# A change to a kernel

A Trainium2 kernel in raw Bass. Each change is traced through the code before it is run; then its result is given, and at the end why.

## The inputs

From the reference program:

~~~python
kernel_name = 'mk_cond_seq_d4_seqx_r4_36b2bd'
~~~

The reference program's inputs, by name, type and shape:

~~~text
x: float32 [64, 64, 256]
cond_256: float32 [64, 64]
L0_cond_norm_w: float32 [256, 64]
L0_cond_up_w: float32 [2048, 256]
L0_cond_down_w: float32 [256, 1024]
L1_cond_attn_gamma_w: float32 [256, 64]
L1_cond_attn_beta_w: float32 [256, 64]
L1_cond_W_q: float32 [256, 256]
L1_cond_W_k: float32 [256, 256]
L1_cond_W_v: float32 [256, 256]
L1_cond_W_o: float32 [256, 256]
L1_cond_attn_alpha_w: float32 [256, 64]
L1_cond_ffn_gamma_w: float32 [256, 64]
L1_cond_ffn_beta_w: float32 [256, 64]
L1_cond_gate_w: float32 [1024, 256]
L1_cond_hidden_w: float32 [1024, 256]
L1_cond_out_w: float32 [256, 1024]
L1_cond_out_b: float32 [256]
L1_cond_ffn_alpha_w: float32 [256, 64]
L2_cond_weight: float32 [256]
L2_cond_bias: float32 [256]
L2_cond_lin_w: float32 [256, 64]
L2_cond_lin_b: float32 [256]
L3_cond_Wd: float32 [128, 256]
L3_cond_bd: float32 [128]
L3_cond_Wu: float32 [256, 128]
L3_cond_bu: float32 [256]
L3_cond_Wdd: float32 [32768, 64]
L3_cond_bdd: float32 [32768]
L3_cond_Wdu: float32 [32768, 64]
L3_cond_bdu: float32 [32768]
~~~

## The kernel

This version passes the check below. Parts that the changes do not touch are left out, as marked.

~~~python
from contextlib import ExitStack
import numpy as np
import concourse.bass as bass
from concourse import mybir
F32 = mybir.dt.float32
F32R = mybir.dt.float32r
BF16 = mybir.dt.bfloat16
I32 = mybir.dt.int32
ALU = mybir.AluOpType
ACT = mybir.ActivationFunctionType
AX = mybir.AxisListType
P = 128
NB, L, D = 64, 64, 256
C = 64
FF = 1024
BN = 128
DC = D // P
FC = FF // P
# ... lines 19 to 24 left out
C_NORM, C_AG, C_AB, C_AA, C_FG, C_FB, C_FA, C_LIN = range(8)
def wait(eng, sem, value):
    if isinstance(value, int) and value <= 0:
        return
    eng.wait_ge(sem, value)
def exists(index, count):
    return not isinstance(index, int) or 0 <= index < count
def at(index, size=1):
# ... lines 33 to 35 left out
def of_parity(n, odd):
    return (n - odd) // 2 + 1
def pipeline(eng, before, blocks, after, body, peeled=2, once=None):
    for n in range(-before, 2):
        body(n, n % 2)
    if once:
        once()
    with eng.Fori(1, (blocks - peeled) // 2) as pair:
        for odd in range(2):
            body(pair * 2 + odd, odd)
    for n in range(blocks - peeled, blocks + after):
        body(n, n % 2)
# ... lines 48 to 52 left out
def build(nc, x, cond_t, cond_w, vectors, masks, w_up, w_down, w_attn, w_ffn, w_hyper, w_base, out):
# ... lines 54 to 56 left out
    with ExitStack() as whole:
        def sem(name):
            return whole.enter_context(nc.semaphore(name))
# ... lines 60 to 69 left out
        CT = sbuf(whole, "CT", [P, 8, DC, NB])
# ... lines 71 to 78 left out
        base = sbuf(whole, "base", [P, 2, D])
# ... lines 80 to 84 left out
        rsqrt_step = sem("rsqrt_step")
# ... lines 86 to 124 left out
        small_in, vec_in, cond2_in, base_ld = sem("small_in"), sem("vec_in"), sem("cond2_in"), sem("base_ld")
        x_in = [sem(f"x_in{i}") for i in range(4)]
        up_ld = [sem(f"up_ld{i}") for i in range(4)]
        down_ld, attn_ld = sem("down_ld"), sem("attn_ld")
        s_zero, s_ident, s_ones, s_step = sem("s_zero"), sem("s_ident"), sem("s_ones"), sem("s_step")
        s_ct, s_abs, s_wsum, s_sq, s_sqd, s_hi, s_tanh = (
            sem("s_ct"), sem("s_abs"), sem("s_wsum"), sem("s_sq"), sem("s_sqd"), sem("s_hi"), sem("s_tanh"))
# ... lines 132 to 134 left out
        wb_made = sem("wb_made")
        with nc.Block() as block:
            @block.sync
            def _(sp):
                def load_x(g):
                    sp.dma_start(X[:, g * XG:(g + 1) * XG, :], x_tiles[:, g * XG:(g + 1) * XG, :]).then_inc(x_in[g], 16)
                def load_up(g):
                    cols = slice(g * FF // 2, (g + 1) * FF // 2)
                    sp.dma_start(up_in[:, :, cols], w_up[:, :, cols]).then_inc(up_ld[g], 16)
                sp.dma_start(cond_in[:, :], cond_t).then_inc(small_in, 16)
                sp.dma_start(condw_in[:, :], cond_w).then_inc(small_in, 16)
# ... lines 146 to 148 left out
                sp.dma_start(down_in[:, :], w_down).then_inc(down_ld, 16)
# ... lines 150 to 152 left out
            def _(pool):
# ... lines 154 to 158 left out
                pool.affine_select(out=ident[:, :], in_=ident[:, :], compare_op=ALU.not_equal, fill=1.0,
                                   base=0, pattern=[[-1, P]], channel_multiplier=1).then_inc(s_ident, 1)
# ... lines 161 to 169 left out
            def _(act):
# ... lines 171 to 181 left out
                for step, g in enumerate((0, 2, 1, 3)):
# ... lines 183 to 185 left out
                    if step == 1:
                        act.wait_ge(vec_in, 32)
                        act.wait_ge(s_ct, 1)
                        for c in range(DC):
                            act.activation(CT[:, C_LIN, c], ct_ps[:, C_LIN, c], ACT.Tanh, bias=lin_b[:, c:c + 1]).then_inc(s_tanh, 1)
# ... lines 191 to 225 left out
        with ExitStack() as s:
            xn = sbuf(s, "a_xn", [P, 4, D])
            h = sbuf(s, "a_h", [P, DC, 512])
            h_hi = sbuf(s, "a_h_hi", [P, 2, DC, 512], F32R)
            h_lo = sbuf(s, "a_h_lo", [P, 2, DC, 512], F32R)
# ... lines 231 to 249 left out
            xn_ready, norm_turned, h_made, hi_made, lo_made = (
                sem("a_xn_ready"), sem("a_norm_turned"), sem("a_h_made"), sem("a_hi_made"), sem("a_lo_made"))
            up_done, gelu_done, prod_done, absmax_done, small_done, quant_done = (
                sem("a_up_done"), sem("a_gelu_done"), sem("a_prod_done"), sem("a_absmax_done"),
                sem("a_small_done"), sem("a_quant_done"))
            round_done, q_turned, qt_made, down_done, resid_done, sq_done = (
                sem("a_round_done"), sem("a_q_turned"), sem("a_qt_made"), sem("a_down_done"), sem("a_resid_done"), sem("a_sq_done"))
            hy_ld = [sem(f"a_hy_ld{i}") for i in range(2)]
            hy_st = [sem(f"a_hy_st{i}") for i in range(2)]
            hy_hi_made, hy_lo_made, hy_done, hy_ev_act, hy_ev_dve = (
                sem("a_hy_hi_made"), sem("a_hy_lo_made"), sem("a_hy_done"), sem("a_hy_ev_act"), sem("a_hy_ev_dve"))
            BLOCKS = TILES // 4
            with nc.Block() as block:
                @block.sync
                def _(sp):
                    sp.dma_start(attn_in[:, :], w_attn).then_inc(attn_ld, 16)
                    sp.dma_start(base_in[:, :, :], w_base).then_inc(base_ld, 16)
                    def load(T, r):
                        wait(sp, hy_lo_made, T - 1)
                        sp.dma_start(hy_in[:, r], w_hyper[:, at(T * 1024, 1024)]).then_inc(hy_ld[r], 16)
                    def body(n, odd):
                        for t in range(4):
# ... lines 272 to 274 left out
                            if exists(T - 3, TILES):
                                wait(sp, hy_ev_act, T - 2)
                                wait(sp, hy_ev_dve, T - 2)
# ... lines 278 to 280 left out
                    for i in range(2):
                        sp.wait_ge(hy_st[i], 16 * TILES // 2)
                @block.gpsimd
                def _(pool):
                    def body(n, odd):
                        for t in range(4):
                            T = n * 4 + t
                            if exists(T, TILES):
                                pool.wait_ge(hy_hi_made, T + 1)
                                wait(pool, hy_done, 2 * (T - 1))
                                pool.tensor_tensor(hy_lo[:, t % 2], hy_in[:, t % 2], hy_hi[:, t % 2].bitcast(F32),
                                                   ALU.subtract).then_inc(hy_lo_made, 1)
                            if t == 2 and exists(n + 1, BLOCKS):
                                wait(pool, hi_made, n + 2)
                                pool.tensor_tensor(h_lo[:, 1 - odd], h[:, :, :], h_hi[:, 1 - odd].bitcast(F32),
                                                   ALU.subtract).then_inc(lo_made, 1)
# ... lines 297 to 303 left out
                def _(act):
                    def body(n, odd):
                        for t in range(4):
# ... lines 307 to 320 left out
                            if exists(T - 1, TILES):
                                act.wait_ge(hy_done, 2 * (T - 1) + 1)
                                if exists(T - 3, TILES):
                                    act.wait_ge(hy_st[(t + 1) % 2], ((n * 4 + t - 1 - (t + 1) % 2) // 2 if isinstance(n, int)
# ... lines 325 to 331 left out
                            if t == 2 and exists(n + 1, BLOCKS):
                                wait(act, h_made, n + 2)
                                wait(act, up_done, 8 * n)
                                wait(act, lo_made, n)
                                act.activation(h_hi[:, 1 - odd], h[:, :, :], ACT.Identity).then_inc(hi_made, 1)
# ... lines 337 to 354 left out
                def _(dve):
                    def body(n, odd):
                        for t in range(4):
# ... lines 358 to 370 left out
                            if t == 1 and exists(n + 1, BLOCKS):
                                dve.wait_ge(norm_turned, n + 2)
                                wait(dve, lo_made, n + 1)
# ... lines 374 to 378 left out
                                ins.then_inc(h_made, 1)
                            if exists(T - 2, TILES):
                                wait(dve, down_done, T - 1)
                                dve.scalar_tensor_tensor(out=X[:, at(T - 2)], in0=y_ps[:, 0:D].unsqueeze(1),
                                                         scalar=y_scale[:, (t + 2) % 4:(t + 2) % 4 + 1], in1=X[:, at(T - 2)],
                                                         op0=ALU.mult, op1=ALU.add).then_inc(resid_done, 1)
# ... lines 385 to 390 left out
                            if exists(T - 1, TILES):
                                dve.wait_ge(hy_done, 2 * (T - 1) + 2)
                                if exists(T - 3, TILES):
                                    dve.wait_ge(hy_st[(t + 1) % 2], ((n * 4 + t - 1 - (t + 1) % 2) // 2 if isinstance(n, int)
# ... lines 395 to 397 left out
                            if exists(T, TILES):
# ... lines 399 to 407 left out
                                dve.tensor_scalar(rounded[:, :], prod[:, r], q_inv[:, r:r + 1], MAGIC,
                                                  ALU.mult, ALU.add).then_inc(round_done, 1)
                                dve.wait_ge(round_done, T + 1)
                                dve.tensor_scalar(quant[:, r], rounded[:, :], MAGIC, None, ALU.subtract).then_inc(quant_done, 1)
                            if isinstance(n, int) and n == 0 and t < 3:
                                dve.wait_ge(x_in[t + 1], 16)
                                dve.wait_ge(s_sqd, 4 * (t + 1))
                                for i in range(4):
                                    tile = (t + 1) * XG + 2 * i + 1
                                    dve.tensor_tensor_reduce(out=square_v[:, i], in0=X[:, tile], in1=X[:, tile], scale=1.0,
                                                             scalar=0.0, op0=ALU.mult, op1=ALU.add,
                                                             accum_out=sumsq[:, tile:tile + 1]).then_inc(s_sqd, 1)
                            if isinstance(n, int) and n == 0 and t == 3:
# ... lines 421 to 423 left out
                            if isinstance(n, int) and n == BLOCKS - 1 and t == 2:
# ... lines 425 to 430 left out
                    def quantise_down_weights():
                        dve.wait_ge(down_ld, 16)
                        dve.tensor_reduce(abs_sum[:, :], down_in[:, :], AX.X, ALU.add,
# ... lines 434 to 437 left out
                        step(dve.tensor_scalar(down_in[:, :], down_in[:, :], w_rec[:, 0:1], MAGIC, ALU.mult, ALU.add))
                        step(dve.tensor_scalar(down_in[:, :], down_in[:, :], MAGIC, 1.0, ALU.subtract, ALU.min))
                        step(dve.tensor_scalar(wd_q[:, :, :].rearrange("p a b -> p (a b)"), down_in[:, :], -1.0, None, ALU.max))
                    def finish_tables():
                        for c in range(DC):
                            step(dve.tensor_scalar(CT[:, C_LIN, c], CT[:, C_LIN, c], l2_b[:, c:c + 1], l2_w[:, c:c + 1], ALU.add, ALU.mult))
                            step(dve.tensor_scalar(CT[:, C_LIN, c], CT[:, C_LIN, c], l2_b[:, c:c + 1], None, ALU.add))
                        step(dve.tensor_tensor(l2_w2[:, :], l2_w, l2_w, ALU.mult))
                        dve.wait_ge(base_ld, 16)
                        for i in range(2):
                            step(dve.scalar_tensor_tensor(out=base[:, i], in0=base_in[:, 2 * i + 1], scalar=0.1,
                                                          in1=base_in[:, 2 * i], op0=ALU.mult, op1=ALU.add))
                    pipeline(dve, 1, BLOCKS, 1, body, once=finish_tables)
                @block.tensor
                def _(pe):
                    def up(T, n, odd, t, half):
                        wait(pe, prod_done, 2 * T - 1 + half)
                        if t == 0 and half == 0:
                            wait(pe, hi_made, n + 1)
                            wait(pe, lo_made, n + 1)
                        tok = slice(t * P, (t + 1) * P)
                        for which in range(2):
                            cols = slice(which * FF + half * 512, which * FF + half * 512 + 512)
                            for c in range(DC):
                                ins = three_pass(pe, u_ps[:, 2 * half + which],
                                                 (h_hi[:, odd, c, tok], h_lo[:, odd, c, tok]),
# ... lines 464 to 474 left out
                    def body(n, odd):
                        for t in range(4):
                            T = n * 4 + t
                            if isinstance(n, int) and n == 0 and t == 0:
# ... lines 479 to 483 left out
                            if exists(T - 2, TILES):
                                wait(pe, qt_made, T - 1)
                                wait(pe, resid_done, T - 2)
                                if isinstance(n, int) and T == 2:
                                    pe.wait_ge(s_step, W_DOWN_STEPS)
                                for f in range(FC):
                                    ins = pe.matmul(y_ps[:, 0:D], q_t[:, t % 2, f], wd_q[:, f],
                                                    start=(f == 0), stop=(f == FC - 1))
# ... lines 492 to 502 left out
                            if exists(T - 1, TILES):
                                wait(pe, quant_done, T)
                                wait(pe, qt_made, T - 1)
                                wait(pe, h_made, n + (2 if t >= 1 else 1)) if not isinstance(n, int) else \
                                    wait(pe, h_made, min(BLOCKS, n + (2 if t >= 1 else 1)))
                                for f in range(FC):
# ... lines 509 to 512 left out
                    pipeline(pe, 1, BLOCKS, 1, body)
# ... lines 514 to 519 left out
        with ExitStack() as s:
            TOK = 256
            SEQ = TOK // L
            BLOCKS = NB // SEQ
            xn = sbuf(s, "b_xn", [P, 2, D])
            h = sbuf(s, "b_h", [P, DC, TOK])
            h_hi = sbuf(s, "b_h_hi", [P, 2, DC, TOK], F32R)
            h_lo = sbuf(s, "b_h_lo", [P, 2, DC, TOK], F32R)
            q_hi = sbuf(s, "b_q_hi", [P, 2, DC * SEQ, 2, L], F32R)
            q_lo = sbuf(s, "b_q_lo", [P, 2, DC * SEQ, 2, L], F32R)
            k_hi = sbuf(s, "b_k_hi", [P, DC * SEQ, L], F32R)
            k_lo = sbuf(s, "b_k_lo", [P, DC * SEQ, L], F32R)
            km_hi = sbuf(s, "b_km_hi", [P, 2, 4, DC * SEQ, L], F32R)
            km_lo = sbuf(s, "b_km_lo", [P, 2, 4, DC * SEQ, L], F32R)
            v_raw = sbuf(s, "b_v_raw", [P, 2, D])
            v_bd = sbuf(s, "b_v_bd", [P, 2, SEQ, 2, 17, 8])
# ... lines 536 to 554 left out
            xn_ready, norm_turned, hg_made, h_made, hi_made, lo_made = (
                sem("b_xn_ready"), sem("b_norm_turned"), sem("b_hg_made"), sem("b_h_made"), sem("b_hi_made"), sem("b_lo_made"))
            q_done, k_done, v_done = sem("b_q_done"), sem("b_k_done"), sem("b_v_done")
            q_hi_made, q_lo_made, k_hi_made, k_lo_made = sem("b_q_hi_made"), sem("b_q_lo_made"), sem("b_k_hi_made"), sem("b_k_lo_made")
            v_made = sem("b_v_made")
            km_in = [sem(f"b_km_in{i}") for i in range(2)]
            KM = 8 * 16
            score_done, max_done, shift_done, exp_done = sem("b_score_done"), sem("b_max_done"), sem("b_shift_done"), sem("b_exp_done")
            p_turned, pt_made, pv_done, recip_done, on_made = (
                sem("b_p_turned"), sem("b_pt_made"), sem("b_pv_done"), sem("b_recip_done"), sem("b_on_made"))
# ... lines 565 to 578 stand in the diff
                            wait(sp, wc_made_lo, n - 1)
                            sp.dma_start(wc_in[:, odd], w_ffn[:, at(n * PIECE, PIECE)]).then_inc(wc_ld[odd], 16)
                        if exists(n + 1, BLOCKS):
                            for part, made, masked in ((k_hi, k_hi_made, km_hi), (k_lo, k_lo_made, km_lo)):
                                wait(sp, made, n + 2)
                                for j in range(4):
                                    rows = slice(32 * j, 32 * (j + 1))
                                    sp.dma_start(masked[rows, nxt, j].rearrange("p a b -> p (a b)").bitcast(F32),
                                                 part[rows, :, :].rearrange("p a b -> p (a b)").bitcast(F32)).then_inc(km_in[nxt], 16)
                            wait(sp, v_made, n + 2)
                            for half in range(2):
                                for j in range(2):
                                    sp.dma_start(v_bd[j * L:(j + 1) * L, nxt, half:SEQ:2, j, 0:16].rearrange("p i a b -> p i (a b)"),
                                                 v_raw[half * L:(half + 1) * L, :, j * P:(j + 1) * P]).then_inc(v_in[nxt], 16)
                    pipeline(sp, 1, BLOCKS, 0, body)
# ... lines 594 to 605 stand in the diff
                            h4 = h[:, :, :].rearrange("p c (b l) -> p c b l", l=L)
                            wait(pool, hg_made, n + 3)
                            pool.tensor_tensor(h4, h4, CT[:, C_AB, :, seqs].unsqueeze(3).to_broadcast([P, DC, SEQ, L]),
                                               ALU.add).then_inc(h_made, 1)
                            wait(pool, hi_made, n + 3)
                            pool.tensor_tensor(h_lo[:, odd], h[:, :, :], h_hi[:, odd].bitcast(F32),
                                               ALU.subtract).then_inc(lo_made, 1)
                        if exists(n, BLOCKS):
# ... lines 614 to 620 stand in the diff
                    def body(n, odd):
                        nxt = 1 - odd
                        for b in range(SEQ):
                            B = n * SEQ + b
                            if exists(B - 4, NB):
                                wait(act, o_turned, B - 3)
                                if b == 0:
                                    wait(act, proj_done, n - 2)
                                act.activation(o_hi[:, nxt, :, b * L:(b + 1) * L], ot_ps[:, 0:P].rearrange("p (a l) -> p a l", l=L),
# ... lines 630 to 646 left out
                            if b == 0 and exists(n + 1, BLOCKS):
                                wait(act, k_done, n + 2)
                                wait(act, km_in[odd], of_parity(n, odd) * KM)
                                act.activation(k_hi[:, :, :].rearrange("p a b -> p (a b)"), g_ps[1][:, :], ACT.Identity).then_inc(k_hi_made, 1)
                            if b == 1 and exists(n + 1, BLOCKS):
                                wait(act, q_done, n + 2)
                                wait(act, score_done, 4 * n)
                                for half in range(2):
                                    ins = act.activation(q_hi[:, nxt, :, half], g_ps[0][:, :].rearrange("p (a t) -> p a t", t=L),
                                                         ACT.Identity, scale=mask[:, half:half + 1])
                                ins.then_inc(q_hi_made, 1)
                            if b == 2 and exists(n + 2, BLOCKS):
                                wait(act, h_made, n + 3)
                                wait(act, v_done, n + 1)
                                wait(act, lo_made, n + 1)
                                act.activation(h_hi[:, odd], h[:, :, :], ACT.Identity).then_inc(hi_made, 1)
                            if b == 2 and exists(n + 1, BLOCKS):
                                wait(act, v_done, n + 2)
                                wait(act, v_in[odd], of_parity(n, odd) * VM)
# ... lines 666 to 673 left out
                            if b == 3 and exists(n, BLOCKS):
                                wait(act, wc_ld[odd], of_parity(n, odd) * 16)
                                act.activation(wc_hi[:, at(n * PIECE, PIECE)], wc_in[:, odd], ACT.Identity).then_inc(wc_made_hi, 1)
                    def late_ready():
                        act.wait_ge(rsqrt_step, 4 * RSQRT_STEPS)
                    pipeline(act, 3, BLOCKS, 2, body, peeled=4, once=late_ready)
                @block.vector
                def _(dve):
                    def body(n, odd):
                        nxt = 1 - odd
                        for b in range(SEQ):
                            B = n * SEQ + b
                            if b == 1 and exists(n + 2, BLOCKS):
                                wait(dve, norm_turned, n + 3)
                                wait(dve, lo_made, n + 2)
                                dve.tensor_tensor(h[:, :, :].rearrange("p c (b l) -> p c b l", l=L),
                                                  tr_ps[:, :].rearrange("p (c b l) -> p c b l", c=DC, l=L),
                                                  CT[:, C_AG, :, at((n + 2) * SEQ, SEQ)].unsqueeze(3).to_broadcast([P, DC, SEQ, L]),
                                                  ALU.mult).then_inc(hg_made, 1)
# ... lines 693 to 697 left out
                            if exists(B - 4, NB):
                                wait(dve, o_hi_made, B - 3)
                                dve.tensor_tensor(o_lo[:, nxt, :, b * L:(b + 1) * L], ot_ps[:, 0:P].rearrange("p (a l) -> p a l", l=L),
                                                  o_hi[:, nxt, :, b * L:(b + 1) * L].bitcast(F32), ALU.subtract).then_inc(o_lo_made, 1)
                            if exists(B, NB):
                                wait(dve, exp_done, B - 1)
                                wait(dve, max_done, B + 1)
                                dve.tensor_tensor(shifted[:, b % 2], scores, s_max[:, b % 2].unsqueeze(2).to_broadcast([P, 8, L]),
                                                  ALU.subtract).then_inc(shift_done, 1)
                            if b == 1 and exists(n + 1, BLOCKS):
                                wait(dve, k_hi_made, n + 2)
                                wait(dve, km_in[odd], of_parity(n, odd) * KM)
                                dve.tensor_tensor(k_lo[:, :, :].rearrange("p a b -> p (a b)"), g_ps[1][:, :],
                                                  k_hi[:, :, :].rearrange("p a b -> p (a b)").bitcast(F32), ALU.subtract).then_inc(k_lo_made, 1)
                            if b >= 2 and exists(n + 1, BLOCKS):
                                half = b - 2
                                wait(dve, q_hi_made, n + 2)
                                dve.scalar_tensor_tensor(out=q_lo[:, nxt, :, half], in0=g_ps[0][:, :].rearrange("p (a t) -> p a t", t=L),
                                                         scalar=mask[:, half:half + 1], in1=q_hi[:, nxt, :, half].bitcast(F32),
                                                         op0=ALU.mult, op1=ALU.subtract).then_inc(q_lo_made, 1)
# ... lines 718 to 722 left out
                            if b == 0 and exists(n - 2, BLOCKS):
                                wait(dve, proj_done, n - 1)
                                wait(dve, y_turned, n - 2)
                                dve.tensor_tensor(y_t[:, :, :].rearrange("p c (b l) -> p c b l", l=L),
                                                  tr_ps[:, :].rearrange("p (c b l) -> p c b l", c=DC, l=L),
                                                  CT[:, C_AA, :, at((n - 2) * SEQ, SEQ)].unsqueeze(3).to_broadcast([P, DC, SEQ, L]),
                                                  ALU.mult).then_inc(yt_made, 1)
                            if exists(B - 2, NB):
                                wait(dve, o_turned, B - 3)
                                wait(dve, recip_done, B - 1)
                                dve.tensor_tensor(o_norm[:, b % 2], sums[:, :, 0:16],
                                                  recip[:, b % 2].unsqueeze(2).to_broadcast([P, 8, 16]), ALU.mult).then_inc(on_made, 1)
                            if b == 2 and exists(n - 2, BLOCKS):
# ... lines 736 to 746 stand in the diff
                    def project(n, odd, which, bank):
                        for o in range(DC):
                            for c in range(DC):
                                ins = three_pass(pe, g_ps[bank][:, o * TOK:(o + 1) * TOK],
                                                 (wb_hi[:, which, c, o * P:(o + 1) * P], wb_lo[:, which, c, o * P:(o + 1) * P]),
                                                 (h_hi[:, odd, c], h_lo[:, odd, c]), c == 0, c == DC - 1)
                        return ins
                    def body(n, odd):
                        nxt = 1 - odd
                        for b in range(SEQ):
                            B = n * SEQ + b
                            if exists(B, NB):
                                if b == 0:
                                    wait(pe, q_lo_made, 2 * n + 2)
                                    wait(pe, km_in[odd], of_parity(n, odd) * KM)
                                wait(pe, shift_done, B - 1)
                                for c in range(DC):
                                    ins = three_pass(pe, s_ps[b % 2][:, c * 256:(c + 1) * 256],
                                                     [m[:, odd, c * SEQ + b].rearrange("p a b -> p (a b)") for m in (q_hi, q_lo)],
                                                     [m[:, odd, :, c * SEQ + b] for m in (km_hi, km_lo)], True, True)
                                ins.then_inc(score_done, 1)
                            if exists(B - 2, NB):
                                wait(pe, pt_made, B - 1)
                                m_odd = odd if b >= 2 else nxt
                                if b == 2:
                                    wait(pe, v_in[odd], of_parity(n, odd) * VM)
# ... lines 773 to 787 left out
                            if exists(n + 1, BLOCKS):
                                if b == 0:
                                    wait(pe, hi_made, n + 2)
                                    wait(pe, lo_made, n + 2)
                                    wait(pe, v_made, n + 1)
                                    project(n + 1, nxt, 1, 1).then_inc(k_done, 1)
                                elif b == 1:
                                    wait(pe, q_lo_made, 2 * n + 2)
                                    project(n + 1, nxt, 0, 0).then_inc(q_done, 1)
                                elif b == 2:
                                    wait(pe, k_lo_made, n + 2)
                                    for i in range(2):
                                        for c in range(DC):
                                            tok = slice(i * P, (i + 1) * P)
                                            ins = three_pass(pe, g_ps[1][:, i * D:(i + 1) * D], (h_hi[:, nxt, c, tok], h_lo[:, nxt, c, tok]),
# ... lines 803 to 815 left out
                            if b == 1 and exists(n - 2, BLOCKS):
                                wait(pe, yt_made, n - 1)
                                if exists(n + 2, BLOCKS):
                                    wait(pe, hg_made, n + 3)
# ... lines 820 to 823 left out
                            if b == 3 and exists(n - 1, BLOCKS):
# ... lines 825 to 827 left out
                                for o in range(DC):
                                    for half in range(2):
                                        ins = three_pass(pe, tr_ps[:, o * TOK:(o + 1) * TOK],
                                                         (wb_hi[:, 3, half, o * P:(o + 1) * P], wb_lo[:, 3, half, o * P:(o + 1) * P]),
                                                         (o_hi[:, nxt, half], o_lo[:, nxt, half]), half == 0, half == 1)
                                ins.then_inc(proj_done, 1)
                    pipeline(pe, 2, BLOCKS, 2, body)
        if DEBUG == "B":
            scope_bc.close()
            return return_after_a(nc, X, out_tiles, whole)
        scope_cd = ExitStack()
        wd = sbuf(scope_cd, "d_wd", [P, 2, 8, D])
        wu = sbuf(scope_cd, "d_wu", [P, 2, 8, D])
        wd_ld, wu_ld = ([sem(f"d_{w}_ld{i}") for i in range(2)] for w in ("wd", "wu"))
# ... lines 842 to 847 stand in the diff
            m, v, sums = mean[:, tiles], var[:, tiles], sumsq[:, tiles]
            def step(ins):
                stat_steps[0] += 1
                ins.then_inc(stat_step, 1)
                dve.wait_ge(stat_step, stat_steps[0])
            dve.wait_ge(stats_done, tiles.stop)
            step(dve.tensor_tensor(m, stats[:, tiles, 1], stats[:, tiles, 4], ALU.add))
            step(dve.tensor_tensor(v, stats[:, tiles, 1], stats[:, tiles, 4], ALU.subtract))
            step(dve.tensor_scalar(m, m, 0.5, None, ALU.mult))
            step(dve.tensor_tensor(v, v, v, ALU.mult))
            step(dve.tensor_tensor(sums, stats[:, tiles, 2], stats[:, tiles, 5], ALU.add))
            step(dve.tensor_scalar(sums, sums, 1.0 / D, None, ALU.mult))
            step(dve.scalar_tensor_tensor(out=v, in0=v, scalar=0.25, in1=sums, op0=ALU.mult, op1=ALU.add))
# ... lines 861 to 866 left out
        with ExitStack() as s:
            TOK = 512
            SEQ = TOK // L
            BLOCKS = NB // SEQ
            STEPS = BLOCKS * FC
            xn = sbuf(s, "c_xn", [P, 4, D])
            h = sbuf(s, "c_h", [P, DC, TOK])
            h_hi = sbuf(s, "c_h_hi", [P, 2, DC, TOK], F32R)
            h_lo = sbuf(s, "c_h_lo", [P, 2, DC, TOK], F32R)
# ... lines 876 to 883 left out
            xn_ready, norm_turned, hg_made, h_made, hi_made, lo_made = (
                sem("c_xn_ready"), sem("c_norm_turned"), sem("c_hg_made"), sem("c_h_made"), sem("c_hi_made"), sem("c_lo_made"))
            up_done, silu_done, prod_done, act_hi_made, act_lo_made, down_done = (
                sem("c_up_done"), sem("c_silu_done"), sem("c_prod_done"), sem("c_act_hi_made"), sem("c_act_lo_made"), sem("c_down_done"))
            yt_made, y_turned, resid_done = sem("c_yt_made"), sem("c_y_turned"), sem("c_resid_done")
            with nc.Block() as block:
                @block.sync
                def _(sp):
                    for n in range(2):
                        for part in range(2):
                            load_adapter(sp, n, n, part)
                @block.gpsimd
                def _(pool):
                    def body(n, odd):
                        if exists(n + 1, BLOCKS):
# ... lines 899 to 905 stand in the diff
                    def body(n, odd):
                        for m in range(FC):
                            M = n * FC + m
                            if exists(M, STEPS):
                                wait(act, up_done, M + 1)
                                wait(act, prod_done, M - 1)
                                act.activation(silu[:, m % 2], u_ps[:, 2 * (m % 2)], ACT.Silu).then_inc(silu_done, 1)
                            if exists(M - 1, STEPS):
                                wait(act, prod_done, M)
                                wait(act, down_done, M - 4)
                                act.activation(act_hi[:, (m + 3) % 4], act_f[:, (m + 1) % 2], ACT.Identity).then_inc(act_hi_made, 1)
                            if m == 3 and exists(n + 1, BLOCKS):
                                wait(act, h_made, n + 2)
                                wait(act, up_done, FC * n)
                                wait(act, lo_made, n)
                                act.activation(h_hi[:, 1 - odd], h[:, :, :], ACT.Identity).then_inc(hi_made, 1)
                    pipeline(act, 1, BLOCKS, 1, body)
                @block.vector
                def _(dve):
                    def body(n, odd):
                        for m in range(FC):
                            M = n * FC + m
# ... lines 928 to 932 left out
                            if exists(M - 1, STEPS):
                                wait(dve, act_hi_made, M)
                                dve.tensor_tensor(act_lo[:, (m + 3) % 4], act_f[:, (m + 1) % 2], act_hi[:, (m + 3) % 4].bitcast(F32),
                                                  ALU.subtract).then_inc(act_lo_made, 1)
# ... lines 937 to 942 left out
                            if m == 2 and exists(n + 1, BLOCKS):
                                wait(dve, norm_turned, n + 2)
                                wait(dve, lo_made, n + 1)
                                seqs = at((n + 1) * SEQ, SEQ)
                                h4 = h[:, :, :].rearrange("p c (b l) -> p c b l", l=L)
                                dve.tensor_tensor(h4, tr_ps[:, :, :].rearrange("p c (b l) -> p c b l", l=L),
                                                  CT[:, C_FG, :, seqs].unsqueeze(3).to_broadcast([P, DC, SEQ, L]), ALU.mult).then_inc(hg_made, 1)
                                wait(dve, hg_made, n + 2)
                                dve.tensor_tensor(h4, h4, CT[:, C_FB, :, seqs].unsqueeze(3).to_broadcast([P, DC, SEQ, L]),
                                                  ALU.add).then_inc(h_made, 1)
                            if m == 1 and exists(n - 1, BLOCKS):
                                wait(dve, down_done, FC * n)
                                wait(dve, y_turned, n - 1)
                                for c in range(DC):
                                    ins = dve.scalar_tensor_tensor(
                                        out=y_t[:, c].rearrange("p (b l) -> p b l", l=L), in0=y_ps[:, c].rearrange("p (b l) -> p b l", l=L),
                                        scalar=out_b[:, c:c + 1], in1=CT[:, C_FA, c, at((n - 1) * SEQ, SEQ)].unsqueeze(2).to_broadcast([P, SEQ, L]),
                                        op0=ALU.add, op1=ALU.mult)
                                ins.then_inc(yt_made, 1)
                            if m == 4 and exists(n - 1, BLOCKS):
                                wait(dve, y_turned, n)
                                xs = X[:, at((n - 1) * 4, 4)]
                                dve.tensor_tensor(xs, tr_ps[:, :, :].rearrange("p a (i d) -> p (a i) d", d=D), xs, ALU.add).then_inc(resid_done, 1)
                            if m == 5 and exists(n - 1, BLOCKS):
                                wait(dve, resid_done, n)
                                for i in range(4):
                                    tile = (n - 1) * 4 + i
                                    dve.bn_stats(stats[:, at(tile)].rearrange("p a b -> p (a b)"),
                                                 X[:, at(tile)].rearrange("p a b -> p (a b)")).then_inc(stats_done, 1)
                            if isinstance(n, int) and n == -1 and m == FC - 1:
# ... lines 973 to 979 stand in the diff
                def _(pe):
                    def body(n, odd):
                        for m in range(FC):
                            M = n * FC + m
                            cols = slice(m * P, (m + 1) * P)
                            if exists(M, STEPS):
                                if m == 0:
                                    wait(pe, hi_made, n + 1)
                                    wait(pe, lo_made, n + 1)
                                wait(pe, prod_done, M - 1)
                                for which, w in ((0, wg), (1, wh)):
                                    for c in range(DC):
                                        ins = three_pass(pe, u_ps[:, 2 * (m % 2) + which], (w[0][:, c, cols], w[1][:, c, cols]),
                                                         (h_hi[:, odd, c], h_lo[:, odd, c]), c == 0, c == DC - 1)
                                ins.then_inc(up_done, 1)
                            if exists(M - 2, STEPS):
# ... lines 996 to 999 left out
                                for o in range(DC):
                                    ins = three_pass(pe, y_ps[:, o], (wo[0][:, f, o * P:(o + 1) * P], wo[1][:, f, o * P:(o + 1) * P]),
                                                     (act_hi[:, (m + 2) % 4], act_lo[:, (m + 2) % 4]), f == 0, f == FC - 1)
# ... lines 1003 to 1010 left out
                            if m == 3 and exists(n - 1, BLOCKS):
                                wait(pe, yt_made, n)
                                if exists(n + 1, BLOCKS):
                                    wait(pe, h_made, n + 2)
# ... lines 1015 to 1019 left out
                    pipeline(pe, 1, BLOCKS, 1, body)
# ... lines 1021 to 1024 left out
        with scope_bc, scope_cd, ExitStack() as s:
            TOK = 512
            SEQ = TOK // L
            BLOCKS = NB // SEQ
            xn = sbuf(s, "d_xn", [P, 4, D])
            x_t = sbuf(s, "d_x_t", [P, 2, DC, TOK])
            down = sbuf(s, "d_down", [P, 2, TOK])
            y_t = sbuf(s, "d_y_t", [P, DC, TOK])
            result = sbuf(s, "d_result", [P, 2, 4, D])
            tr_ps = psum(s, "d_tr_ps", [P, DC, 512])
            dn_ps = psum(s, "d_dn_ps", [P, 512])
# ... lines 1036 to 1042 stand in the diff
            with nc.Block() as block:
                @block.sync
                def _(sp):
                    def body(n, odd):
                        if exists(n, BLOCKS) and not (isinstance(n, int) and n < 2):
                            wait(sp, down_done, n - 1)
                            load_adapter(sp, n, odd, 0)
                            wait(sp, up_done, n - 1)
                            load_adapter(sp, n, odd, 1)
                    pipeline(sp, 0, BLOCKS, 0, body)
                    for i in range(2):
                        sp.wait_ge(stored[i], 16 * BLOCKS // 2)
# ... lines 1055 to 1061 stand in the diff
                    pipeline(pool, 0, BLOCKS, 0, body)
                @block.scalar
                def _(act):
                    def late_ready():
                        act.wait_ge(norm_ready, 2)
                    def body(n, odd):
                        if exists(n + 1, BLOCKS):
                            wait(act, norm_turned, n + 1)
                            for i in range(4):
# ... lines 1071 to 1080 left out
                            if exists(n - 3, BLOCKS):
                                act.wait_ge(stored[1 - odd], ((n - 1 - (1 - odd)) // 2) * 16)
                            act.activation(result[:, 1 - odd], out_ps[:, :, :].rearrange("p a (i d) -> p (a i) d", d=D),
                                           ACT.Copy).then_inc(res_made, 1)
                            wait(act, res_made, n)
                            act.dma_start(out_tiles[:, at((n - 1) * 4, 4), :], result[:, 1 - odd]).then_inc(stored[1 - odd], 16)
                    pipeline(act, 1, BLOCKS, 1, body, once=late_ready)
                @block.vector
                def _(dve):
# ... lines 1090 to 1098 stand in the diff
                                ins = dve.scalar_tensor_tensor(
                                    out=x_t[:, nxt, c].rearrange("p (b l) -> p b l", l=L), in0=tr_ps[:, c].rearrange("p (b l) -> p b l", l=L),
                                    scalar=l2_w2[:, c:c + 1], in1=CT[:, C_LIN, c, at((n + 1) * SEQ, SEQ)].unsqueeze(2).to_broadcast([P, SEQ, L]),
                                    op0=ALU.mult, op1=ALU.add)
                            ins.then_inc(xt_made, 1)
                        if exists(n, BLOCKS):
                            wait(dve, up_done, n + 1)
                            wait(dve, y_turned, n)
                            for c in range(DC):
                                ins = dve.scalar_tensor_tensor(out=y_t[:, c], in0=up_ps[:, c], scalar=b_up[:, c:c + 1],
                                                               in1=x_t[:, odd, c], op0=ALU.add, op1=ALU.add)
                            ins.then_inc(yt_made, 1)
                        if isinstance(n, int) and n == -1:
                            norm_statistics(dve, LATE)
                    pipeline(dve, 1, BLOCKS, 0, body)
                @block.tensor
                def _(pe):
                    def body(n, odd):
                        if exists(n, BLOCKS):
                            wait(pe, xt_made, n + 1)
                            wait(pe, wd_made, n + 1)
                            wait(pe, relu_done, n)
                            for b in range(SEQ):
                                for q in range(2):
                                    for c in range(DC):
                                        ins = pe.matmul(dn_ps[q * 64:(q + 1) * 64, b * L:(b + 1) * L],
                                                        wd[:, odd, b, c * P + q * 64:c * P + (q + 1) * 64],
# ... lines 1126 to 1142 left out
                        if exists(n, BLOCKS):
                            wait(pe, relu_done, n + 1)
                            wait(pe, wu_made, n + 1)
                            wait(pe, yt_made, n)
                            for b in range(SEQ):
                                for q in range(4):
                                    ins = pe.matmul(up_ps[(q % 2) * 64:(q % 2 + 1) * 64, q // 2, b * L:(b + 1) * L],
                                                    wu[:, odd, b, q * 64:(q + 1) * 64], down[:, odd, b * L:(b + 1) * L],
                                                    start=True, stop=True)
                            ins.then_inc(up_done, 1)
                    pipeline(pe, 1, BLOCKS, 1, body)
DEBUG = ""
def return_after_a(nc, X, out_tiles, whole):
    done = whole.enter_context(nc.semaphore("dbg_done"))
    with nc.Block() as block:
        @block.sync
        def _(sp):
            sp.dma_start(out_tiles, X[:, :, :]).then_inc(done, 16)
            sp.wait_ge(done, 16)
# ... lines 1162 to 1197 left out
~~~

## The check

Each version is built for the chip and then run in the instruction-level simulator with its race detector on. The run must end, and the outputs must be finite and agree with the reference within bounds. A version can fail by a data race, a semaphore race, a deadlock, NaN or inf, wrong values, a read of memory that it has not written, or a refusal by the build. The simulator fills memory that was never written with NaN and refuses most reads of bytes that still belong to an earlier tile.

## Change 1, to the kernel above

~~~diff
--- before.py
+++ after.py
@@ -565,14 +565,15 @@
             o_turned, o_hi_made, o_lo_made = sem("b_o_turned"), sem("b_o_hi_made"), sem("b_o_lo_made")
             proj_done, yt_made, y_turned, resid_done, sq_done = (
                 sem("b_proj_done"), sem("b_yt_made"), sem("b_y_turned"), sem("b_resid_done"), sem("b_sq_done"))
-            v_init, wc_made_hi, wc_made_lo = sem("b_v_init"), sem("b_wc_hi"), sem("b_wc_lo")
+            v_init, km_init, wc_made_hi, wc_made_lo = sem("b_v_init"), sem("b_km_init"), sem("b_wc_hi"), sem("b_wc_lo")
             wc_ld = [sem(f"b_wc_ld{i}") for i in range(2)]
             v_in = [sem(f"b_v_in{i}") for i in range(2)]
             VM = 4 * 16
             with nc.Block() as block:
                 @block.sync
                 def _(sp):
-                    sp.wait_ge(v_init, 5)
+                    sp.wait_ge(v_init, 4)
+                    sp.wait_ge(km_init, 1)
                     def body(n, odd):
                         nxt = 1 - odd
                         if exists(n, BLOCKS):
@@ -594,12 +595,11 @@
                 @block.gpsimd
                 def _(pool):
                     pool.memset(v_bd[:, :, :, :, :, :].rearrange("p a b c d e -> p (a b c d e)"), 0.0).then_inc(v_init, 1)
-                    for masked in (km_hi, km_lo):
-                        pool.memset(masked[:, :, :, :, :].rearrange("p a b c d -> p (a b c d)").bitcast(F32), 0.0).then_inc(v_init, 1)
                     for j in range(2):
-                        pool.wait_ge(v_init, 3 + j)
+                        pool.wait_ge(v_init, 1 + j)
                         pool.memset(v_bd[j * L:(j + 1) * L, :, :, j, 16].rearrange("p a b c -> p (a b) c"), 1.0).then_inc(v_init, 1)
-                    pool.wait_ge(v_init, 5)
+                    pool.memset(km_lo[:, :, :, :, :].rearrange("p a b c d -> p (a b c d)").bitcast(F32), 0.0).then_inc(v_init, 1)
+                    pool.wait_ge(v_init, 4)
                     def body(n, odd):
                         if exists(n + 2, BLOCKS):
                             seqs = at((n + 2) * SEQ, SEQ)
@@ -614,7 +614,7 @@
                             wait(pool, wc_made_hi, n + 1)
                             pool.tensor_tensor(wc_lo[:, at(n * PIECE, PIECE)], wc_in[:, odd],
                                                wc_hi[:, at(n * PIECE, PIECE)].bitcast(F32), ALU.subtract).then_inc(wc_made_lo, 1)
-                    pipeline(pool, 2, BLOCKS, 0, body)
+                    pipeline(pool, 1, BLOCKS, 0, body)
                 @block.scalar
                 def _(act):
                     act.activation(warm[:, :], ident[:, 0:1], ACT.Exp)
@@ -736,11 +736,19 @@
                                 wait(dve, y_turned, n - 1)
                                 xs = X[:, at((n - 2) * 2, 2)]
                                 dve.tensor_tensor(xs, tr_ps[:, :].rearrange("p (i d) -> p i d", d=D), xs, ALU.add).then_inc(resid_done, 1)
+                            if isinstance(n, int) and n == -2 and b == 1:
+                                h4 = h[:, :, :].rearrange("p c (b l) -> p c b l", l=L)
+                                dve.wait_ge(hg_made, 1)
+                                dve.tensor_tensor(h4, h4, CT[:, C_AB, :, 0:SEQ].unsqueeze(3).to_broadcast([P, DC, SEQ, L]),
+                                                  ALU.add).then_inc(h_made, 1)
+                                dve.wait_ge(hi_made, 1)
+                                dve.tensor_tensor(h_lo[:, 0], h[:, :, :], h_hi[:, 0].bitcast(F32), ALU.subtract).then_inc(lo_made, 1)
                         if isinstance(n, int) and n == -2:
                             rsqrt_all(dve, sumsq, 1.0 / D, 1e-6, LATE)
                         if isinstance(n, int) and n == BLOCKS:
                             dve.wait_ge(sq_done, EARLY.stop // 2)
                             rsqrt_all(dve, sumsq, 1.0 / D, 1e-6, EARLY)
+                    dve.memset(km_hi[:, :, :, :, :].rearrange("p a b c d -> p (a b c d)").bitcast(F32), 0.0).then_inc(km_init, 1)
                     pipeline(dve, 2, BLOCKS, 2, body)
                 @block.tensor
                 def _(pe):
@@ -842,6 +850,7 @@
         def load_adapter(sp, n, odd, part):
             rows = scratch[at(part * NB + n * 8, 8), :].rearrange("b (p f) -> p b f", p=P)
             sp.dma_start((wd, wu)[part][:, odd], rows).then_inc((wd_ld, wu_ld)[part][odd], 16)
+        wd_made, wu_made = sem("d_wd_made"), sem("d_wu_made")
         stats_done, stat_step, norm_ready = sem("stats_done"), sem("d_stat_step"), sem("d_norm_ready")
         stat_steps = [0]
         def norm_statistics(dve, tiles):
@@ -899,7 +908,15 @@
                             wait(pool, hi_made, n + 2)
                             pool.tensor_tensor(h_lo[:, 1 - odd], h[:, :, :], h_hi[:, 1 - odd].bitcast(F32),
                                                ALU.subtract).then_inc(lo_made, 1)
-                    pipeline(pool, 0, BLOCKS, 0, body)
+                    def add_base():
+                        for n in range(2):
+                            pool.wait_ge(wd_ld[n], 16)
+                            pool.tensor_tensor(wd[:, n], wd[:, n], base[:, 0].unsqueeze(1).to_broadcast([P, SEQ, D]),
+                                               ALU.add).then_inc(wd_made, 1)
+                            pool.wait_ge(wu_ld[n], 16)
+                            pool.tensor_tensor(wu[:, n], wu[:, n], base[:, 1].unsqueeze(1).to_broadcast([P, SEQ, D]),
+                                               ALU.add).then_inc(wu_made, 1)
+                    pipeline(pool, 0, BLOCKS, 0, body, once=add_base)
                 @block.scalar
                 def _(act):
                     act.activation(warm[:, :], ident[:, 0:1], ACT.Silu)
@@ -973,7 +990,7 @@
                                 dve.wait_ge(hi_made, 1)
                                 dve.tensor_tensor(h_lo[:, 0], h[:, :, :], h_hi[:, 0].bitcast(F32), ALU.subtract).then_inc(lo_made, 1)
                                 rsqrt_all(dve, sumsq, 1.0 / D, 1e-6, LATE)
-                            if isinstance(n, int) and n == BLOCKS - 1 and m == FC - 1:
+                            if isinstance(n, int) and n == BLOCKS - 1 and m == 2:
                                 norm_statistics(dve, EARLY)
                     pipeline(dve, 1, BLOCKS, 1, body)
                 @block.tensor
@@ -1036,7 +1053,6 @@
             up_ps = psum(s, "d_up_ps", [P, DC, 512])
             out_ps = psum(s, "d_out_ps", [P, 2, 512])
             stored = [sem(f"d_stored{i}") for i in range(2)]
-            wd_made, wu_made = sem("d_wd_made"), sem("d_wu_made")
             xn_ready, norm_turned, xt_made, down_done, relu_done, up_done, yt_made, y_turned, res_made = (
                 sem("d_xn_ready"), sem("d_norm_turned"), sem("d_xt_made"), sem("d_down_done"), sem("d_relu_done"),
                 sem("d_up_done"), sem("d_yt_made"), sem("d_y_turned"), sem("d_res_made"))
@@ -1055,7 +1071,7 @@
                 @block.gpsimd
                 def _(pool):
                     def body(n, odd):
-                        if exists(n, BLOCKS):
+                        if exists(n, BLOCKS) and not (isinstance(n, int) and n < 2):
                             wait(pool, wu_ld[odd], of_parity(n, odd) * 16)
                             pool.tensor_tensor(wu[:, odd], wu[:, odd], base[:, 1].unsqueeze(1).to_broadcast([P, SEQ, D]),
                                                ALU.add).then_inc(wu_made, 1)
@@ -1090,9 +1106,10 @@
                     def body(n, odd):
                         if exists(n + 1, BLOCKS):
                             nxt = 1 - odd
-                            wait(dve, wd_ld[nxt], of_parity(n + 1, nxt) * 16)
-                            dve.tensor_tensor(wd[:, nxt], wd[:, nxt], base[:, 0].unsqueeze(1).to_broadcast([P, SEQ, D]),
-                                              ALU.add).then_inc(wd_made, 1)
+                            if not (isinstance(n, int) and n + 1 < 2):
+                                wait(dve, wd_ld[nxt], of_parity(n + 1, nxt) * 16)
+                                dve.tensor_tensor(wd[:, nxt], wd[:, nxt], base[:, 0].unsqueeze(1).to_broadcast([P, SEQ, D]),
+                                                  ALU.add).then_inc(wd_made, 1)
                             wait(dve, norm_turned, n + 2)
                             wait(dve, yt_made, n)
                             for c in range(DC):
~~~

### Trace

1. The diff, hunk by hunk.
- Stage B setup: new semaphore `km_init`; SP waits `v_init >= 4` and `km_init >= 1` instead of `v_init >= 5`.
- B Pool: the `km_hi` memset leaves; the `km_lo` memset moves behind the ones-memsets of `v_bd`; waits become `1 + j` and 4.
- B Pool: `pipeline(pool, 1, ...)` drops trip n = -2.
- B DVE: trip n = -2, b = 1 takes the bias add on `h` (`h_made`) and the `h_lo[:, 0]` subtraction (`lo_made`); the `km_hi` memset increments `km_init`.
- `wd_made`, `wu_made` are declared before stage C.
- C Pool: `add_base` adds `base` into `wd[:, n]`, `wu[:, n]` for n = 0, 1.
- C DVE: `norm_statistics(dve, EARLY)` moves from m = 7 to m = 2 of the last block.
- D Pool and D DVE: the base adds for blocks 0 and 1 are skipped.

2. `v_init` count. The zero memset gives 1. j = 0 waits 1 and gives 2; j = 1 waits 2 and gives 3; the `km_lo` memset gives 4. The j = 1 memset and the `km_lo` memset have no wait between them, but nobody waits on 3. Both waits are for 4, the total. They write different tensors. SP's DMAs into `km_hi`, `km_lo`, `v_bd` come after `v_init >= 4` and `km_init >= 1`, so the zeros land first. PE reads `km_hi` behind `km_in[odd]`, which follows those DMAs. The DVE memset writes an F32 view of SBUF, a legal operand.

3. What goes with Pool's trip n = -2 in stage B? BLOCKS = 16. Only `exists(n + 2, BLOCKS)` holds there: waits `hg_made >= 1` and `hi_made >= 1`, one `h_made`, one `lo_made`, with odd = -2 % 2 = 0. The DVE block repeats exactly these: `CT[:, C_AB, :, 0:SEQ]` equals `at((n + 2) * SEQ, SEQ)` at n = -2, and the output is `h_lo[:, 0]`. The multiply that gives `hg_made` 1 stands earlier in the same b = 1 body, and `dve.wait_ge(hg_made, 1)` covers the same-engine read of `h`. All inputs start at partition 0.

4. Can `dve.wait_ge(hi_made, 1)` block for ever? ACT at n = -2, b = 2 waits `h_made >= 1`, while `v_done` and `lo_made` at -1 are skipped. ACT's earlier printed work at n = -3 and n = -2 fails its `exists` tests (B negative, n + 1 = -1). Lines 630 to 646 and 666 to 673 are left out. The late rsqrt that DVE now delays is awaited in `late_ready`, after trip n = 1. No cycle is visible.

5. `h_made` and `lo_made` now have two incrementers. Is the order fixed? Pool at n = -1 waits `hg_made >= 2`. DVE gives that at n = -1, b = 1, after `wait(dve, lo_made, n + 2)` = 1, which is the completion of its own subtraction; that subtraction waited `hi_made >= 1`, which followed `h_made >= 1`. So DVE's increments are value 1 and Pool's begin at value 2. The same wait stops the overwrite of `h` before the subtraction has read it. Totals stay 16.

6. `add_base` in stage C. BLOCKS = 8, `SEQ` = 8, matching `wd` of shape [P, 2, 8, D]. SP loads both slots at the start of the stage, one DMA on each of `wd_ld[0]`, `wd_ld[1]`, `wu_ld[0]`, `wu_ld[1]`, so 16 is the full count. `base` was written in `finish_tables` of stage A; `wd` and `wu` live in `scope_cd`, opened before stage C. The four adds write disjoint slices on SBUF, legal for GpSimd. They follow trips 0 and 1 and wait only on DMAs, so they delay `lo_made` 4 without a cycle. At the end of C, `wd_made` = 2 and `wu_made` = 2.

7. Stage D counts. Pool skips n = 0, 1. The loop starts at pair 1, so n = 2, odd = 0: `of_parity(2, 0) * 16` = 32, the second load into slot 0; `wu_made` becomes 3, and PE waits n + 1 = 3. Last trip n = 7: `of_parity(7, 1)` = 4, 64; loads into slot 1 are n = 1, 3, 5, 7; `wu_made` = 8. DVE skips n = -1 and n = 0; at n = 1, nxt = 0, it waits `wd_ld[0] >= 32`, which needs SP's `down_done >= 1` from PE block 0. That needs `xt_made >= 1` (DVE n = -1) and `wd_made >= 1`, already met. `wd_made` becomes 3 for PE at n = 2. PE's waits for 1 and 2 are met by ordered or block-separated increments, since both adds ended in the earlier block. The removed DVE waits on `wd_ld` guarded only the add.

8. Did the removed adds separate neighbours on DVE? At n = -1 and n = 0 the next instruction is the `x_t` write behind `norm_turned`; it touches neither `wd` nor anything written just before without a wait. At n = -1, `norm_statistics(dve, LATE)` opens with its `stats_done` wait.

9. The moved `norm_statistics(dve, EARLY)`. It waits `stats_done >= tiles.stop`, which DVE itself increments: 4 at each m = 5 with `exists(n - 1, BLOCKS)`. Before n = 7, m = 2, trips n = 1 to 6 have run, so `stats_done` reaches 24; at the old place it reached 28. If `EARLY.stop` exceeds 24, DVE waits on itself. The definition is left out, but stage B bounds it. There the `LATE` rsqrt is awaited by ACT only after trip n = 1, and in stage D `late_ready` follows n = 1, by which time ACT has normalised blocks 0, 1, 2, tiles 0 to 11; so `EARLY.stop` is at least 12. In B, at n = BLOCKS = 16, the wait is `sq_done >= EARLY.stop // 2`, at most 15 or 16 pairs, a loose bound. `TILES` = 64·64/128 = 32, and the passing code gives at most 28. A split at 16 or 24 passes; 28 would hang. The printed lines do not fix the value.

10. Does the earlier call conflict on `sumsq`, `mean`, `var`? `sums` overwrites `sumsq[:, EARLY]`. The reader of the rsqrt result for `xn` in stage C is ACT or DVE in lines left out. The last normalisation, block 7, takes tiles 28 to 31, outside `EARLY`. At m = 2 DVE has passed `wait(dve, norm_turned, n + 2)` of trip n = 6, value 8, so every `xn` of the stage was made and transposed. The neighbour before is m = 1's `y_t` write from `y_ps`, disjoint from the statistics. `stats` tiles below `EARLY.stop` are covered by the `stats_done` wait. Each `step` waits on its own increment, and n = 7 is a peeled trip, so `stat_steps` stays static.

11. Weighing. Steps 2 to 8 and 10 close on printed waits. The open risk is the self-wait of step 9, a deadlock only if `EARLY.stop` is above 24, which the printed lines do not show. The riskiest new access is DVE's read of `h` for `h_lo[:, 0]` and the handover to Pool, closed by `wait(dve, lo_made, n + 2)` before the next write of `h`. The version is expected to pass.

Verdict before the run: it passes the check (chance of passing: 80 in 100).

### Result

The version failed with a data race.

~~~text
RaceCondition: Serialization hazard (Pool instruction with Q7 core 0 writing SBUF partitions 64-79 then Pool instruction with Q7 core 4 writing SBUF partitions 64-79): the earlier instruction is Pool instruction #61 and engine Pool is only synchronized with Pool instructions through #60 when the current instruction issues; two Q7 cores both reading, or both writing, the same 16 SBUF partitions at the same time can corrupt data and hang the Pool engine (seen on trn2 hardware). Make the Pool engine wait for the earlier instruction's completion before it issues the current one.
Earlier instruction:
I-3860 :  PL Memset wait:S[b_v_init]>=2 out=[dt.float32@b_v_bd_set+139528:[[2176, 64], [272, 8], [1, 8]]] mode=Const constant=1065353216  update:S[b_v_init]++1
Current instruction:
I-3861 :  PL Memset out=[dt.float32@b_km_lo_set:[[4096, 128], [1, 4096]]] mode=Const constant=0  update:S[b_v_init]++1
~~~

## Trying a fix

The message pairs two Pool memsets: the earlier, I-3860, waits `b_v_init` >= 2 and writes 1.0 into `v_bd`; the current, I-3861, zeroes `km_lo` and has no wait. Both touch partitions 64-79. The j = 1 memset starts at partition 64, so Q7 core 0 serves those partitions; the `km_lo` memset starts at partition 0, so core 4 serves them. Different tensors do not help, because the hazard is per partition. Counts: zero memset 1, j = 0 gives 2, j = 1 gives 3. The moved `km_lo` line issues after a wait for only 2; before the change a wait for 5 followed j = 1. A repair must wait for 3 between the two, which keeps the new memset order. The wait for 4 already covers the Pool body, and the `add_base` operands all start at partition 0.

~~~diff
--- before.py
+++ after.py
@@ -599,4 +599,5 @@
                         pool.wait_ge(v_init, 1 + j)
                         pool.memset(v_bd[j * L:(j + 1) * L, :, :, j, 16].rearrange("p a b c -> p (a b) c"), 1.0).then_inc(v_init, 1)
+                    pool.wait_ge(v_init, 3)
                     pool.memset(km_lo[:, :, :, :, :].rearrange("p a b c d -> p (a b c d)").bitcast(F32), 0.0).then_inc(v_init, 1)
                     pool.wait_ge(v_init, 4)
~~~

With `v_init` at 3 the zero memset and both ones-memsets have completed, so no other Q7 core still writes partitions 64-79 when the `km_lo` memset issues. The wait is reachable, since three earlier increments exist, and the total of 4 awaited by Pool and SP stays. It adds no cycle. The remaining risk is a second fault that this one hid: `EARLY.stop` above 24 would make DVE wait on itself in stage C, and several lines are left out. Chance of passing: 85 in 100.

The patched version passed the check.

The run confirms that the wait for 3 closes the reported hazard, and shows no second fault that the check finds; it stayed in the simulator, and the patched version was not run on a chip. The patch cures the fault. It gives up only the overlap between the j = 1 ones-memset and the `km_lo` memset; every part of the change stays, though no hunk was tested alone. The feared self-wait on `stats_done` did not occur.

## Why change 1 failed

The deciding rule comes from the message: two Q7 cores must not both write, or both read, the same 16 SBUF partitions at once, whatever the tensors. The Trainium skill, GPSIMD Engine Reference, says that consecutive Pool instructions are no barrier between cores; the case it warns of is a read of another core's output. In the passing kernel the unwaited memsets all spanned 128 partitions, and waits stood around both ones-memsets. The message says that such a pair can corrupt data and hang the Pool engine, as seen on trn2 hardware.

The trace in hindsight. Step 2 saw the pair and dismissed it: "The j = 1 memset and the `km_lo` memset have no wait between them ... They write different tensors." It assumed that disjoint bytes make two unordered Pool instructions safe and checked only the semaphore values. The removed lines were a clue: `pool.wait_ge(v_init, 3 + j)` at j = 1 already stood between the two ones-memsets, which share neither bytes nor partitions, and `pool.wait_ge(v_init, 5)` closed them. The skill's warning that Pool order is no barrier between cores was never applied.

Step 11's claim that step 2 closes on printed waits is false. Step 9's self-wait on `stats_done` is no fault: the patched version keeps `m == 2` and passes, so `EARLY.stop` is at most 24. Step 10 names the wrong neighbour: at m = 2 the printed `act_lo` subtraction under `exists(M - 1, STEPS)` comes after m = 1's `y_t` write and before the moved call. The slip did no harm, since `act_lo` is disjoint from the statistics too.

To carry over. When Pool instructions are reordered, compare the start partition and the partition range of each with those of the Pool instructions not yet waited for. The cores are counted from the start partition, so two instructions with different starts can put two cores on the same 16 partitions. If both cores write there, or both read there, a completion wait or an explicit drain must stand between the two instructions, even when the tensors are disjoint. Here a write that starts at partition 64 stood beside a 128-partition write.
